# A change to a kernel

A Trainium2 kernel in raw Bass. Each change is traced through the code before it is run; then its result is given, and at the end why.

## The inputs

The reference program's inputs, by name, type and shape:

~~~text
L0_attn_hidden_states: float32 [1, 2048, 1024]
L0_attn_wq: float32 [1024, 1024]
L0_attn_bq: float32 [1024]
L0_attn_wk: float32 [1024, 1024]
L0_attn_bk: float32 [1024]
L0_attn_wv: float32 [1024, 1024]
L0_attn_bv: float32 [1024]
L0_attn_wl: float32 [1024, 1024]
L0_attn_bl: float32 [1024]
L0_ffn_w1: float32 [2752, 1024]
L0_ffn_w2: float32 [2752, 1024]
L0_ffn_w3: float32 [1024, 2752]
~~~

## The kernel

This version passes the check below. Parts that the changes do not touch are left out, as marked.

~~~python
from contextlib import ExitStack
import numpy as np
import concourse.bass as bass
from concourse import mybir
F32 = mybir.dt.float32
F16 = mybir.dt.float16
I32 = mybir.dt.int32
I8 = mybir.dt.int8
ALU = mybir.AluOpType
ACT = mybir.ActivationFunctionType
AX = mybir.AxisListType
ALL_MAX = bass.bass_isa.ReduceOp.max
P = 128
QUAD = 32
BANK = 512
# ... lines 16 to 19 left out
BLOCK = 64
# ... lines 21 to 25 left out
LEVELS = len(NF4) - 1
# ... lines 27 to 45 left out
        self.sem, self.base, self.off = sem, 0, 0
# ... lines 47 to 53 left out
def layer(nc, x, wq, bq, wk, bk, wv, bv, w1, w2, w3, out):
    TOK, E = x.shape[-2:]
    FF = w1.shape[0]
    HD = QUAD
    HEADS = E // HD
    C = E // P
    T = TOK // P
    SB = TOK // BANK
    ST_BLOCK = BANK // P
    FT = FF // P
    REST = FF - FT * P
    NB = E // BLOCK
    HALVES = E // BANK
    GROUP = 2
# ... lines 68 to 71 left out
    with ExitStack() as whole:
        def sem(name):
            return whole.enter_context(nc.semaphore(name))
        def keep(name, shape, dt=F32):
            return whole.enter_context(nc.sbuf_tensor(name, shape, dt))
        bank = whole.enter_context(nc.psum_tensor("bank", [P, 8, BANK], F32))
        ident = keep("ident", [P, P])
# ... lines 79 to 103 left out
        with nc.Block() as block:
            @block.sync
            def _(sp):
                both(attend_sync, feed_sync, sp)
            @block.gpsimd
            def _(pool):
                both(attend_gpsimd, feed_gpsimd, pool)
            @block.vector
            def _(dve):
                both(attend_vector, feed_vector, dve)
            @block.scalar
            def _(act):
                both(attend_scalar, feed_scalar, act)
            @block.tensor
            def _(pe):
                both(attend_tensor, feed_tensor, pe)
def attention(nc, g):
    C, T, E, NB, FT, REST, HEADS, HD, ST_BLOCK = (g[k] for k in "C T E NB FT REST HEADS HD ST_BLOCK".split())
    bank, ident, sem = g["bank"], g["ident"], g["sem"]
# ... lines 123 to 131 left out
    with ExitStack() as mine:
        def sb(name, shape, dt=F32):
            return mine.enter_context(nc.sbuf_tensor(name, shape, dt))
# ... lines 135 to 138 left out
        LOADS = 8
# ... lines 140 to 146 left out
        TURN = 6
        w_in = [[sem(f"w_in{m}_{k}") for k in range(LOADS)] for m in range(3)]
# ... lines 149 to 155 left out
        w_turned = sem("w_turned")
        w_hi_done = sem("w_hi_done")
        w_lo_done = sem("w_lo_done")
# ... lines 159 to 167 left out
        held = sem("held")
        def load_x(sp, n, slot):
            sp.dma_start(x_nat[:, slot], x_dram[bass.ds(n * P, P), :]).then_inc(x_in[slot], 16)
        def load_res(sp, n):
            sp.dma_start(x_res[:], x_dram[bass.ds(n * P, P), :]).then_inc(res_in, 16)
        def moments(dve, rows, part, mv, ve, ready):
            for h in range(2):
                last = nc.vector.bn_stats(part[:, h], rows[:, h * BANK:(h + 1) * BANK])
            seq.mark(last)
            seq.wait(dve)
            dve.sem_inc(held, 1)
# ... lines 179 to 181 left out
        def norm_stats(dve, n, slot, loaded):
            dve.wait_ge(x_in[slot], 16 * loaded)
# ... lines 184 to 187 left out
        def norm_apply(dve, n, slot):
            dve.wait_ge(rstd_ready, n + 1)
            nc.vector.tensor_scalar(x_nat[:, slot], x_nat[:, slot], mean_var[:, 0:1], rstd[:, 0:1],
                                    ALU.subtract, ALU.mult).then_inc(normed, 1)
        def turn(rows, done):
            for h in range(2):
                for c in range(4 * h, 4 * h + 4):
                    last = nc.tensor.transpose(bank[:, TURN + h, (c % 4) * P:(c % 4 + 1) * P], rows[:, c * P:(c + 1) * P], ident[:])
                last.then_inc(done, 1)
        def split_hi(act, n, hi, turned, hi_done):
            for h in range(2):
                act.wait_ge(turned, 2 * n + h + 1)
                nc.scalar.activation(hi[:, 4 * h:4 * h + 4].rearrange("p c s -> p (c s)"), bank[:, TURN + h],
                                     ACT.Copy, scale=X_SCALE).then_inc(hi_done, 1)
        def split_lo(dve, n, lo, hi, hi_done, lo_done):
            for h in range(2):
                dve.wait_ge(hi_done, 2 * n + h + 1)
                nc.vector.scalar_tensor_tensor(lo[:, 4 * h:4 * h + 4].rearrange("p c s -> p (c s)"), bank[:, TURN + h], X_SCALE,
                                               hi[:, 4 * h:4 * h + 4].rearrange("p c s -> p (c s)"),
                                               ALU.mult, ALU.subtract).then_inc(lo_done, 1)
        RING = 4
        FILLS = C * 2
        PART = C // LOADS
# ... lines 211 to 213 left out
        with (nc.sbuf_tensor("w_raw1", [P, C, E], F32) as w_raw1, nc.sbuf_tensor("w_raw2", [P, C, E], F32) as w_raw2,
# ... lines 215 to 218 left out
            def _(sp):
                for m in range(3):
                    rows = w_qkv[m].rearrange("(t p) d -> p t d", p=P)
                    for k in range(LOADS):
                        part = slice(k * PART, (k + 1) * PART)
                        sp.dma_start(w_raw[m][:, part], rows[:, part]).then_inc(w_in[m][k], 16)
                sp.wait_ge(w_turned, FILLS)
                load_x(sp, 0, 0)
                load_x(sp, 1, 1)
                for m in range(3):
                    sp.dma_start(bias[:, m], b_qkv[m].rearrange("(o n) -> o n", o=1).to_broadcast([P, E])).then_inc(bias_in, 16)
            @block.gpsimd
            def _(pool):
                pool.memset(ident[:], 0.0).then_inc(consts_set, 1)
# ... lines 233 to 247 left out
            def _(dve):
                def look(m, k):
                    dve.wait_ge(w_in[m][k], 16)
# ... lines 251 to 270 left out
                for m in range(3):
                    dve.wait_ge(scale_set, m + 1)
                    for f in range(FILLS):
                        n = m * FILLS + f
                        c, half = f // 2, f % 2
                        dst = (slice(None), m, c, slice(half * BANK, half * BANK + BANK))
                        dve.wait_ge(w_hi_done, n + 1)
                        nc.vector.scalar_tensor_tensor(wT_lo[dst], bank[:, n % RING], w_scale[:, m:m + 1], wT_hi[dst],
                                                       ALU.mult, ALU.subtract).then_inc(w_lo_done, 1)
# ... lines 280 to 288 left out
                dve.wait_ge(lo_looked, 3 * C)
                nc.vector.tensor_reduce(lo_sum[:, 0:1], lo_sums[:], AX.X, ALU.max).then_inc(lo_sum_ready, 1)
            @block.scalar
            def _(act):
                def look_at_lo(q):
                    act.wait_ge(w_lo_done, 2 * q + 2)
# ... lines 295 to 298 left out
                for m in range(3):
                    act.wait_ge(scale_set, m + 1)
                    for f in range(FILLS):
                        n = m * FILLS + f
                        c, half = f // 2, f % 2
                        act.wait_ge(w_turned, n + 1)
                        nc.scalar.activation(wT_hi[:, m, c, half * BANK:half * BANK + BANK], bank[:, n % RING],
                                             ACT.Copy, scale=w_scale[:, m:m + 1]).then_inc(w_hi_done, 1)
# ... lines 307 to 311 left out
            def _(pe):
                pe.wait_ge(consts_set, 5 + LEVELS)
                for m in range(3):
                    for k in range(LOADS):
                        pe.wait_ge(w_in[m][k], 16)
                    for f in range(FILLS):
                        n = m * FILLS + f
                        c, half = f // 2, f % 2
                        if n >= RING:
                            pe.wait_ge(w_lo_done, n - RING + 1)
                        for j in range(BANK // P):
                            t = half * (BANK // P) + j
                            last = nc.tensor.transpose(bank[:, n % RING, j * P:(j + 1) * P],
                                                       w_raw[m][:, t, c * P:(c + 1) * P], ident[:])
                        last.then_inc(w_turned, 1)
# ... lines 327 to 369 left out
        PROJ_RING = 4
# ... lines 371 to 374 left out
        LOOP = (T - 4) // 2
# ... lines 376 to 383 left out
        def middle_steps(eng, step, feed):
# ... lines 385 to 387 left out
            step(T - 2, 0, None)
            step(T - 1, 1, None, normalize=False, feed=feed)
        def last_steps(step, feed):
            step(T, 0, None, project=False, normalize=False, feed=feed)
            step(T + 1, 1, None, project=False, normalize=False, attend=False, feed=feed)
        IN_LOOP = (5, 4)
        assert FT == 2 + 3 * LOOP + 1 and REST
        def looks(n, u, it):
# ... lines 396 to 398 left out
            tiles = {0: (0,), 1: (1,), T - 2: (FT - 1, FT)}.get(n, ())
            return [(tile, m, tile * 3 + m, P if tile < FT else REST) for tile in tiles for m in range(3)]
        def sync(sp, feed):
            def load_ff(tile, m, j, rows):
                first = tile * P
                sp.wait_ge(absmax_done, j + 1)
                if m == 2:
                    sp.sem_inc(held, 1)
                if m < 2:
                    sp.dma_start(ff_raw[0:rows], (w1, w2)[m][bass.ds(first, rows), :]).then_inc(ff_in, 16)
                else:
                    sp.dma_start(ff_raw[:, 0:C * rows].rearrange("p (t h) -> p t h", t=C),
                                 w3.rearrange("(t p) h -> p t h", p=P)[:, :, bass.ds(first, rows)]).then_inc(ff_in, 16)
            def step(n, u, it, project=True, normalize=True, attend=True, end=True, feed=None):
                todo = looks(n, u, it)
                if normalize and not (it is None and n + 2 >= T):
# ... lines 415 to 421 left out
                if feed and attend and not project:
# ... lines 423 to 426 left out
                    sp.wait_ge(x2_out, 32 * (T - ST_BLOCK + 1))
# ... lines 428 to 440 left out
                if end:
                    sp.wait_ge(x2_lo_done, 2 * n)
                    sp.sem_inc(held, 1)
                    for dram, part in ((x2_hi_dram, x2_hi), (x2_lo_dram, x2_lo)):
                        sp.dma_start(dram[bass.ds((n - 2) * P, P), :], part[:].rearrange("p c s -> p (c s)")).then_inc(x2_out, 16)
# ... lines 446 to 448 left out
            sp.sem_inc(x2_out, 32)
            all_steps(sp, step, feed)
            sp.wait_ge(x1_out, 16 * T)
            sp.wait_ge(x2_out, 32 * (T + 1))
# ... lines 453 to 469 left out
        def vector(dve, feed):
            def evacuate(n, u, m, h):
                i = 2 * m + h
                cols = slice(h * BANK, (h + 1) * BANK)
                dve.wait_ge(projected, 6 * n + i + 1)
                nc.vector.scalar_tensor_tensor(qkv[:, m, cols], bank[:, (6 * u + i) % PROJ_RING], un_scale[:, m:m + 1],
                                               bias[:, m, cols], ALU.mult, ALU.add).then_inc(evacuated, 1)
            def look_at(tile, m, j, rows):
                dve.wait_ge(ff_in, 16 * (j + 1))
                if m < 2:
                    part, blocks = slice(0, rows), NB
                else:
                    part, blocks = slice(0, P), C * rows // BLOCK
                if rows == P:
                    to = absmax[:].rearrange("p t m b -> p (t m b)")[:, bass.ds(j * NB, NB)]
                else:
                    to = absmax[part, tile, m, 0:NB] if m < 2 else absmax[:, tile, m, 0::P // rows]
                nc.vector.tensor_reduce(to, ff_raw[part, 0:blocks * BLOCK].rearrange("p (b e) -> p b e", e=BLOCK),
                                        AX.X, ALU.max, apply_absolute_value=True).then_inc(absmax_done, 1)
            def step(n, u, it, project=True, normalize=True, attend=True, end=True, feed=None):
# ... lines 490 to 525 left out
                if attend:
# ... lines 527 to 529 left out
                    nc.vector.tensor_tensor(probs[:], scores, row_max[:].unsqueeze(2).to_broadcast([P, QUAD, HEADS]),
                                            ALU.subtract).then_inc(centered, 1)
                    if feed:
                        next(feed)
                if end:
                    dve.wait_ge(rstd2_ready, n - 1)
                    dve.wait_ge(x1_out, 16 * (n - 1))
                    nc.vector.tensor_scalar(x_res[:], x_res[:], mean_var2[:, 0:1], rstd2[:, 0:1],
                                            ALU.subtract, ALU.mult).then_inc(normed2, 1)
# ... lines 539 to 576 left out
                if it is not None or n + 2 < T:
# ... lines 578 to 583 left out
            dve.sem_inc(absmax_done, 1)
            dve.sem_inc(x2_lo_done, 2)
            dve.wait_ge(consts_set, 5 + LEVELS)
# ... lines 587 to 590 left out
        def scalar(act, feed):
            def place(diag, compact, done):
                for rows in quadrants:
                    last = nc.scalar.activation(diag[rows, :, rows], compact[rows].rearrange("p (t h) -> p t h", h=HEADS), ACT.Copy)
                last.then_inc(done, 1)
# ... lines 596 to 625 left out
        def tensor(pe, feed):
            def project_one(n, u, it, m, with_lo, between=None):
                for h in range(2):
                    i = 2 * m + h
                    to = bank[:, (6 * u + i) % PROJ_RING]
                    cols = slice(h * BANK, (h + 1) * BANK)
# ... lines 632 to 634 left out
                    for c in range(C):
                        passes.append((xT_hi[:, u, c], wT_hi[:, m, c, cols]))
                        if with_lo:
                            passes.append((xT_hi[:, u, c], wT_lo[:, m, c, cols]))
                        passes.append((xT_lo[:, u, c], wT_hi[:, m, c, cols]))
                    skip = len(passes) * 2 // 3 if with_lo else len(passes) // 2
                    slots = 2 * len(passes) - skip
                    for j, (x, w) in enumerate(passes):
                        ins = nc.tensor.matmul(to, x, w, start=j == 0, stop=j == len(passes) - 1)
                        if j == len(passes) - 1:
                            ins.then_inc(projected, 1)
                        slot = h * len(passes) + j - skip
                        if between and slot >= 0:
                            between(slot * QUAD // slots, (slot + 1) * QUAD // slots)
            def step(n, u, it, project=True, normalize=True, attend=True, end=True, feed=None,
                         with_lo=False):
                def score(first, last):
                    if first == 0:
# ... lines 653 to 656 left out
                    for t in range(first, last):
                        ins = nc.tensor.matmul(scores[:, t], q_diag[:, t], kT[:, t], start=True, stop=True)
                    if last == QUAD:
                        ins.then_inc(scores_done, 1)
                def mix(first, last):
                    if first == 0:
                        pe.wait_ge(p_placed, n)
                        pe.wait_ge(v_ready, n)
                    for t in range(first, last):
                        ins = nc.tensor.matmul(context[:, t], p_diag[:, t], vT[:, t], start=True, stop=True)
                    if last == QUAD:
# ... lines 668 to 671 left out
                elif attend:
                    score(0, QUAD)
                if normalize:
# ... lines 675 to 677 left out
                    turn(x_nat[:, 1 - u], x_turned)
                if project:
                    project_one(n, u, it, 1, with_lo)
                if end:
# ... lines 682 to 686 left out
                    turn(x_res[:], x2_turned)
                if project:
                    project_one(n, u, it, 2, with_lo, mix if attend else None)
                elif attend:
# ... lines 691 to 705 left out
            last_steps(step, feed)
        return sync, gpsimd, vector, scalar, tensor, ff_raw, x1_out, x2_out
def feed_forward(nc, g):
    C, T, E, NB, FT, REST, SB, HALVES, GROUP, ST_BLOCK = (g[k] for k in "C T E NB FT REST SB HALVES GROUP ST_BLOCK".split())
    bank, ident, sem = g["bank"], g["ident"], g["sem"]
    absmax, compare_bias, power = (g[k] for k in "absmax compare_bias power".split())
    top, top_all, pow2, inv_pow2, w_scale, un_scale = (g[k] for k in "top top_all pow2 inv_pow2 w_scale un_scale".split())
# ... lines 713 to 719 stand in the diff
    WINDOWS = 6
    STEP_STARTS = (0, 17, 34, 50, 66, 78, 6 * LEVELS)
    with ExitStack() as mine:
# ... lines 723 to 738 stand in the diff
        acc = sb("acc", [P, T, E])
        spare = g["ff_raw"]
        squares = spare[:, 0:(FT + 1) * 2 * NB].rearrange("p (t m b) -> p t m b", m=2, b=NB)
        norms = spare[:, (FT + 1) * 2 * NB:][:, 0:(FT + 1) * 2].rearrange("p (t m) -> p t m", m=2)
        norm_prod = spare[:, (FT + 1) * 2 * (NB + 1):][:, 0:FT + 1]
        seq = Count(sem("scale_seq"))
        inv_ready = sem("inv_ready")
        ff_max = sem("ff_max")
        ff_max_all = sem("ff_max_all")
        ff_floor = sem("ff_floor")
        ff_root = sem("ff_root")
# ... lines 750 to 764 stand in the diff
        hidden_done = [sem("hidden_done0"), sem("hidden_done1")]
        h_hi_done = sem("h_hi_done")
        h_lo_done = [sem("h_lo_done0"), sem("h_lo_done1")]
        down_read = [sem("down_read0"), sem("down_read1")]
        down_done = [sem("down_done0"), sem("down_done1")]
# ... lines 770 to 776 stand in the diff
            m, ahead = UNIT[v]
            rows, cols = rows_of(m, size)
            if size == P:
                part = table[:].rearrange("p t m b -> p (t m b)")[:, bass.ds((r * 2 + ahead) * (3 * NB) + m * NB, NB)]
            else:
                part = table[0:rows, r * 2 + ahead, m, 0:NB] if m < 2 else table[:, r * 2 + ahead, m, 0::P // size]
            return part.unsqueeze(2).to_broadcast([rows, cols // BLOCK, BLOCK])
        def rounds(eng, body):
            with eng.Fori(0, ROUNDS - 2) as r:
                body(r, FULL)
            body(ROUNDS - 2, (P, P, P, REST))
            body(ROUNDS - 1, (P, REST, 0, 0))
        def size_of(v, sizes):
            return sizes[UNIT[v][1]] if v < len(UNIT) else 0
        def steps_of(w, sizes):
            steps = [divmod(at, LEVELS) for at in range(STEP_STARTS[w], STEP_STARTS[w + 1])]
            return [(AHEAD + v, k) for v, k in steps if size_of(AHEAD + v, sizes)]
        FULL = (P, P, P, P)
        first_units = [[(v, k) for k in range(LEVELS)] for v in range(AHEAD)]
        def portion(steps, i, n):
# ... lines 797 to 825 stand in the diff
                    if w + 1 < WINDOWS and size_of(v, sizes):
# ... lines 827 to 832 stand in the diff
                    sp.dma_start(part[:, tiles].rearrange("p t c s -> p t (c s)"),
                                 dram.rearrange("(t p) f -> p t f", p=P)[:, tiles]).then_inc(x2_in[b], 16)
            for v in range(2):
                load(0, v, P)
            yield
            load_tokens(0)
            yield
            load(0, 2, P)
# ... lines 841 to 852 stand in the diff
        def gpsimd(pool):
# ... lines 854 to 868 stand in the diff
                pool.wait_ge(h_hi_done, tile * SB + sb_ + 1)
                nc.gpsimd.tensor_tensor(hT_lo[0:rows, p, cols], hidden[0:rows, par], hT_hi[0:rows, p, cols],
# ... lines 871 to 877 stand in the diff
                    v = AHEAD + w
                    if w + 1 < WINDOWS and size_of(v + 1, sizes):
# ... lines 880 to 885 stand in the diff
                            times_absmax(r, v, size_of(v, sizes))
                        hidden_lo(r, w // 2, w % 2 * 2 + 1, sizes[w // 2])
                    else:
                        for i in range(T // 2):
                            add_down(r, (w - 4) * (T // 2) + i)
                        if size_of(v, sizes):
                            times_absmax(r, v, size_of(v, sizes))
            pool.sem_inc(summed, 2)
            pool.wait_ge(ff_max, 1)
            nc.gpsimd.partition_all_reduce(top_all[:], top[:], P, ALL_MAX).then_inc(ff_max_all, 1)
            pool.wait_ge(inv_ready, 1)
            divide(0, 0, P)
            pool.wait_ge(ff_floor, 1)
            nc.gpsimd.tensor_tensor(top_all[:, 3:4], pow2[:, 3:4], power[:, 1:2], ALU.pow).then_inc(ff_root, 1)
            divide(0, 1, P)
            yield
# ... lines 902 to 910 stand in the diff
            def compare(r, steps, sizes):
                for v, k in steps:
                    size = size_of(v, sizes)
                    rows, cols = rows_of(UNIT[v][0], size)
                    unit = r * 6 + v
# ... lines 916 to 930 stand in the diff
                act.wait_ge(h_lo_done[par], tile * 2 + sb_ // 2 + 1)
                nc.scalar.activation(hidden[0:rows, par], bank[0:rows, GATE + par], ACT.Silu,
                                     scale=un_scale[0:rows, 0:1]).then_inc(silu_done, 1)
            def hidden_hi(r, p, sb_, rows):
                tile, par = r * 2 + p, sb_ % 2
                act.wait_ge(hidden_done[par], tile * 2 + sb_ // 2 + 2)
                nc.scalar.activation(hT_hi[0:rows, p, sb_ * BANK:(sb_ + 1) * BANK], hidden[0:rows, par], ACT.Copy).then_inc(h_hi_done, 1)
            def drain(r, st):
                act.wait_ge(down_done[1], r * T + st + 1)
                act.wait_ge(summed, r * T + st + 1)
                nc.scalar.activation(down_part[:, st % 2], down_bank(st, 1), ACT.Copy,
                                     scale=un_scale[:, 2:3]).then_inc(down_read[1], 1)
            def body(r, sizes):
                for w in range(WINDOWS):
                    v = AHEAD + w
                    steps, turn = steps_of(w, sizes), size_of(v - 1, sizes)
                    if w < 4:
                        compare(r, portion(steps, 0, 4), sizes)
                        if w > 0:
                            hidden_hi(r, (w - 1) // 2, (w - 1) % 2 * 2 + 1, sizes[(w - 1) // 2])
# ... lines 951 to 957 stand in the diff
                        silu(r, w // 2, w % 2 * 2 + 1, sizes[w // 2])
                        continue
                    tiles = T // 2
                    for i in range(tiles):
                        compare(r, portion(steps, i, tiles), sizes)
                        if w == 4 and i == 1:
# ... lines 964 to 970 stand in the diff
            yield
            compare(0, first_units[0][5:7], FULL)
            yield
            compare(0, first_units[0][7:9], FULL)
# ... lines 975 to 984 stand in the diff
            for b in range(SB):
                tiles = slice(b * ST_BLOCK, (b + 1) * ST_BLOCK)
                act.dma_start(acc[:, tiles], x1_dram.rearrange("(t p) e -> p t e", p=P)[:, tiles]).then_inc(acc_in, 16)
            compare(0, first_units[2][6:], FULL)
            rounds(act, body)
        def vector(dve):
            V = nc.vector
            def sum_steps(r, steps, sizes):
                for v, k in steps:
                    rows, cols = rows_of(UNIT[v][0], size_of(v, sizes))
                    unit = r * 6 + v
                    total = bank[0:rows, SUM:SUM + 2].rearrange("p b n -> p (b n)")[:, 0:cols]
                    dve.wait_ge(sign_set, unit * LEVELS + k + 1)
                    part = signs[0:rows, ring(v, k), 0:cols]
                    dve.wait_ge(sign_used, unit * LEVELS + SIGN_RING + k)
                    if k == 0:
                        V.tensor_scalar(total, part, HALF_STEP[0], None, ALU.mult).then_inc(sign_used, 1)
# ... lines 1002 to 1019 stand in the diff
                if rows == P:
                    dve.wait_ge(up_done, tile * SB + sb_ + 1)
                up = bank[0:rows, UP + par] if rows == P else bank[rows:2 * rows, GATE + par]
                V.scalar_tensor_tensor(hidden[0:rows, par], up, un_scale[0:rows, 1:2], hidden[0:rows, par],
                                       ALU.mult, ALU.mult).then_inc(hidden_done[par], 1)
            def then(ins):
                seq.mark(ins)
                seq.wait(dve)
            def look_at_scales():
                for m in range(3):
                    then(V.tensor_reduce(top[:, m:m + 1], absmax[:, :, m], AX.XY, ALU.max))
                then(V.tensor_tensor(squares, absmax[:, :, 0:2], absmax[:, :, 0:2], ALU.mult))
                then(V.tensor_reduce(norms, squares, AX.X, ALU.add))
                then(V.tensor_tensor(norm_prod, norms[:, :, 0], norms[:, :, 1], ALU.mult))
                V.tensor_reduce(top[:, 3:4], norm_prod, AX.X, ALU.max).then_inc(ff_max, 1)
            def invert(first, last):
                tiles = slice(first, last)
                V.reciprocal(inv_absmax[:, tiles], inv_absmax[:, tiles]).then_inc(inv_ready, 1)
            def first_reciprocals():
                then(V.tensor_scalar(inv_absmax[:], absmax[:], TINY, None, ALU.max))
                invert(0, 2)
            def floor_scales():
                dve.wait_ge(ff_max_all, 1)
                V.tensor_scalar(pow2[:], top_all[:], TINY, None, ALU.max).then_inc(ff_floor, 1)
            def set_scales():
                dve.wait_ge(ff_root, 1)
                then(V.tensor_copy(pow2[:, 3:4], top_all[:, 3:4]))
                then(V.tensor_scalar(pow2[:].bitcast(I32), pow2[:].bitcast(I32), EXPONENT_BITS, None, ALU.bitwise_and))
                then(V.reciprocal(inv_pow2[:], pow2[:]))
                then(V.tensor_scalar(w_scale[:, 0:3], inv_pow2[:, 0:3], 2.0 ** 14, None, ALU.mult))
                for m in range(3):
                    last = V.tensor_scalar(absmax[:, :, m], absmax[:, :, m], w_scale[:, m:m + 1], None, ALU.mult)
                last.then_inc(scaled, 1)
            def set_un_scales():
                then(V.tensor_scalar(un_scale[:, 0:2], pow2[:, 0:2], 2.0 ** -14 / X_SCALE, None, ALU.mult))
                then(V.tensor_scalar(un_scale[:, 1:2], un_scale[:, 1:2], inv_pow2[:, 3:4], 2.0 ** -2, ALU.mult, ALU.mult))
                then(V.tensor_scalar(un_scale[:, 2:3], pow2[:, 2:3], pow2[:, 3:4], 2.0 ** (2 - 14), ALU.mult, ALU.mult))
            def add_down(r, st):
                dve.wait_ge(acc_in, 16 * SB)
                dve.wait_ge(down_done[0], r * T + st + 1)
                V.scalar_tensor_tensor(acc[:, st, 0:BANK], down_bank(st, 0), un_scale[:, 2:3], acc[:, st, 0:BANK],
# ... lines 1061 to 1073 stand in the diff
                    tiles = T // 2
# ... lines 1075 to 1087 stand in the diff
            yield
            floor_scales()
            yield
            set_scales()
            sum_steps(0, first_units[0][:3], FULL)
            yield
            set_un_scales()
            sum_steps(0, first_units[0][3:6], FULL)
            invert(2, FT // 2)
            yield
            sum_steps(0, first_units[0][6:8], FULL)
            yield
            yield
            invert(FT // 2, FT + 1)
            sum_steps(0, first_units[0][8:], FULL)
# ... lines 1103 to 1131 stand in the diff
                pe.wait_ge(x2_in[sb_], 32)
                pe.wait_ge(hidden_done[par], tile * 2 + sb_ // 2 + 1)
                if p == 0 and sb_ < 2:
                    for h in range(HALVES):
                        pe.wait_ge(down_read[h], r * T + 1 + sb_)
                if rows < P:
                    products = ((0, GATE, gate_done, 2 * rows),)
                else:
                    products = ((0, GATE, gate_done, P), (1, UP, up_done, P))
# ... lines 1141 to 1147 stand in the diff
                        nc.tensor.matmul(dst, hi, x2T_hi[:, toks, c], start=c == 0, stop=False)
                        nc.tensor.matmul(dst, hi, x2T_lo[:, toks, c], start=False, stop=False)
                        last = nc.tensor.matmul(dst, lo, x2T_hi[:, toks, c], start=False, stop=c == C - 1)
                    last.then_inc(done, 1)
            def down(r, st, rows):
                toks = slice(st * P, (st + 1) * P)
# ... lines 1154 to 1164 stand in the diff
                        nc.tensor.matmul(dst, hT_hi[k, p, toks], w3T_hi[k, p, cols], start=p == 0, stop=False)
                        nc.tensor.matmul(dst, hT_hi[k, p, toks], w3T_lo[k, p, cols], start=False, stop=False)
# ... lines 1167 to 1191 stand in the diff
        "L0_ffn_w1", "L0_ffn_w2", "L0_ffn_w3"]
def kernel(**inputs):
    import concourse.bacc as bacc
    from concourse.bass_utils import run_bass_kernel_spmd
    nc = bacc.Bacc("TRN2", target_bir_lowering=False, num_devices=1)
    arrays, args = {}, []
    for name in _INS:
# ... lines 1199 to 1206 left out
~~~

## The check

Each version is built for the chip and then run in the instruction-level simulator with its race detector on. The run must end, and the outputs must be finite and agree with the reference within bounds. A version can fail by a data race, a semaphore race, a deadlock, NaN or inf, wrong values, a read of memory that it has not written, or a refusal by the build. The simulator fills memory that was never written with NaN and refuses most reads of bytes that still belong to an earlier tile.

## Change 1, to the kernel above

~~~diff
--- before.py
+++ after.py
@@ -713,7 +713,9 @@
     x1_dram, x2_hi_dram, x2_lo_dram, out = (g[k] for k in "x1_dram x2_hi_dram x2_lo_dram out".split())
     w1, w2, w3 = g["w1"], g["w2"], g["w3"]
     out_dram = out.rearrange("a s e -> (a s) e")
-    SUM, GATE, UP, TURN = 0, 2, 4, 6
+    SUM, GATE, UP, DOWN = 0, 2, 4, 6
+    DOWN_SETS = ((DOWN, DOWN + 1), (GATE, UP), (GATE + 1, UP + 1))
+    SLOTS = 3
     ROUNDS = (FT + 1) // GROUP
     UNIT = ((0, 0), (1, 0), (0, 1), (1, 1), (2, 0), (2, 1), (0, 2), (1, 2), (0, 3))
     AHEAD = 3
@@ -723,16 +725,16 @@
         def sb(name, shape, dt=F32):
             return mine.enter_context(nc.sbuf_tensor(name, shape, dt))
         inv_absmax = sb("inv_absmax", [P, FT + 1, 3, NB])
-        codes = sb("codes", [P, 2, E])
         w12T_hi = sb("w12T_hi", [P, 2, 2, C, P], F16)
         w12T_lo = sb("w12T_lo", [P, 2, 2, C, P], F16)
         w3T_hi = sb("w3T_hi", [P, 2, E], F16)
         w3T_lo = sb("w3T_lo", [P, 2, E], F16)
         hT_hi = sb("hT_hi", [P, 2, SB * BANK], F16)
         hidden = sb("hidden", [P, 2, BANK])
-        w_nat = sb("w_nat", [P, 2, E])
+        hT_lo = sb("hT_lo", [P, 2, SB * BANK], F16)
         signs = sb("signs", [P, SIGN_RING, E], I8)
-        hT_lo = sb("hT_lo", [P, 2, SB * BANK], F16)
+        w_nat = sb("w_nat", [P, SLOTS, E])
+        half = sb("half", [P, 2, E], F16)
         down_part = sb("down_part", [P, 2, BANK])
         x2T_hi = sb("x2T_hi", [P, T, C, P], F16)
         x2T_lo = sb("x2T_lo", [P, T, C, P], F16)
@@ -750,15 +752,15 @@
         scaled = sem("scaled")
         x2_in = [sem(f"x2_in{b}") for b in range(SB)]
         acc_in = sem("acc_in")
-        w_in = [sem("ffw_in0"), sem("ffw_in1")]
+        w_in = [sem(f"ffw_in{i}") for i in range(SLOTS)]
         divided = sem("divided")
         held = sem("held3")
         sign_set = sem("sign_set")
         sign_used = sem("sign_used")
         rounded = sem("rounded")
-        w_turned = sem("ffw_turned")
-        w_hi_done = sem("ffw_hi_done")
-        w_lo_done = sem("ffw_lo_done")
+        half_hi_done = sem("half_hi_done")
+        half_lo_done = sem("half_lo_done")
+        w_ready = sem("ffw_ready")
         gate_done = sem("gate_done")
         up_done = sem("up_done")
         silu_done = sem("silu_done")
@@ -770,7 +772,7 @@
         summed = sem("summed")
         stored = sem("stored")
         def down_bank(st, h):
-            return bank[:, (GATE, UP)[h] + st % 2]
+            return bank[:, DOWN_SETS[st % 3][h]]
         def rows_of(m, size):
             return (size, E) if m < 2 else (P, C * size)
         def per_block(table, r, v, size):
@@ -797,29 +799,50 @@
             return steps[i * len(steps) // n:(i + 1) * len(steps) // n]
         def ring(v, k):
             return (LEVELS * v + k) % SIGN_RING
-        def split_parts(w12T, w3T, m, par, h, size):
-            if m == 1 and size < P:
-                return (w12T[:, par, 0, 4 * h:4 * h + 4, size:2 * size],
-                        bank[:, TURN + h].rearrange("p (c s) -> p c s", s=P)[:, :, 0:size])
-            if m < 2:
-                return (w12T[:, par, m, 4 * h:4 * h + 4, 0:size],
-                        bank[:, TURN + h].rearrange("p (c s) -> p c s", s=P)[:, :, 0:size])
-            return w3T[0:size, par, h * BANK:(h + 1) * BANK], bank[0:size, TURN + h]
+        def part_of(tensor, v, size, slot):
+            m, _ = UNIT[v]
+            rows, cols = rows_of(m, size)
+            if m < 2 or size == P:
+                return tensor[0:rows, slot]
+            return tensor[:, slot].rearrange("p (t h) -> p t h", t=C)[:, :, 0:size]
+        def codes_of(v, size):
+            m, _ = UNIT[v]
+            rows, cols = rows_of(m, size)
+            if m < 2 or size == P:
+                return w_nat[0:rows, v % SLOTS]
+            return w_nat[:, v % SLOTS, 0:cols].rearrange("p (t h) -> p t h", t=C)
         def sync(sp):
             def load(r, v, size):
                 m, ahead = UNIT[v]
                 rows, cols = rows_of(m, size)
-                unit, slot = r * 6 + v, v % 2
+                unit, slot = r * 6 + v, v % SLOTS
                 first = (r * 2 + ahead) * P
-                if v >= 2:
-                    sp.wait_ge(sign_set, (unit - 1) * LEVELS)
-                    if m == 2:
-                        sp.sem_inc(held, 1)
+                if v >= SLOTS:
+                    sp.wait_ge(half_lo_done, unit - SLOTS + 1)
+                    sp.sem_inc(held, 1)
                 if m < 2:
                     sp.dma_start(w_nat[0:rows, slot], (w1, w2)[m][bass.ds(first, rows), :]).then_inc(w_in[slot], 16)
                 else:
                     sp.dma_start(w_nat[:, slot, 0:cols].rearrange("p (t h) -> p t h", t=C),
                                  w3.rearrange("(t p) h -> p t h", p=P)[:, :, bass.ds(first, size)]).then_inc(w_in[slot], 16)
+            def turn(r, v, size):
+                m, ahead = UNIT[v]
+                rows, par, unit = rows_of(m, size)[0], ahead % 2, r * 6 + v
+                if m < 2:
+                    if v >= AHEAD:
+                        sp.wait_ge(hidden_done[1], (r * 2 + ahead - 2) * 2 + 3)
+                        sp.sem_inc(held, 1)
+                    first = size if m == 1 and size < P else 0
+                    to = [w[:, par, 0 if first else m, :, first:first + size] for w in (w12T_hi, w12T_lo)]
+                else:
+                    for h in range(HALVES):
+                        sp.wait_ge(down_done[h], r * T + 1)
+                        sp.sem_inc(held, 1)
+                    to = [w[:, par].rearrange("p (c s) -> p c s", s=P) for w in (w3T_hi, w3T_lo)]
+                for i, done in enumerate((half_hi_done, half_lo_done)):
+                    sp.wait_ge(done, unit + 1)
+                    sp.sem_inc(held, 1)
+                    sp.dma_start_transpose(to[i], half[0:rows, i]).then_inc(w_ready, 16)
             def body(r, sizes):
                 for w in range(WINDOWS):
                     v = AHEAD + 1 + w
@@ -827,6 +850,8 @@
                         load(r, v, size_of(v, sizes))
                     elif w + 1 == WINDOWS and sizes[3]:
                         load(r + 1, AHEAD, sizes[3])
+                    if size_of(AHEAD + w - 1, sizes):
+                        turn(r, AHEAD + w - 1, size_of(AHEAD + w - 1, sizes))
             def load_tokens(b):
                 tiles = slice(b * ST_BLOCK, (b + 1) * ST_BLOCK)
                 for part, dram in ((x2T_hi, x2_hi_dram), (x2T_lo, x2_lo_dram)):
@@ -841,12 +866,14 @@
             for b in range(1, SB - 1):
                 load_tokens(b)
             yield
+            turn(0, 0, P)
             load(0, 3, P)
             yield
             load_tokens(SB - 1)
+            turn(0, 1, P)
             rounds(sp, body)
             for st in range(T):
-                sp.wait_ge(down_read[0], (ROUNDS - 1) * T + st + 3)
+                sp.wait_ge(down_read[0], (ROUNDS - 1) * T + st + 4)
                 sp.wait_ge(summed, (ROUNDS - 1) * T + st + 1 + 2)
                 sp.dma_start(out_dram[st * P:(st + 1) * P, :], acc[:, st]).then_inc(stored, 16)
             sp.wait_ge(stored, 16 * T)
@@ -854,15 +881,19 @@
             def divide(r, v, size):
                 m, _ = UNIT[v]
                 rows, cols = rows_of(m, size)
-                slot = v % 2
-                pool.wait_ge(w_in[slot], (r * 3 + v // 2 + 1) * 16)
+                slot = v % SLOTS
+                pool.wait_ge(w_in[slot], (r * (6 // SLOTS) + v // SLOTS + 1) * 16)
                 part = w_nat[0:rows, slot, 0:cols].rearrange("p (b e) -> p b e", e=BLOCK)
                 nc.gpsimd.tensor_tensor(part, part, per_block(inv_absmax, r, v, size), ALU.mult).then_inc(divided, 1)
             def times_absmax(r, v, size):
                 rows, cols = rows_of(UNIT[v][0], size)
                 pool.wait_ge(sign_used, (r * 6 + v + 1) * LEVELS + SIGN_RING)
-                part = codes[0:rows, v % 2, 0:cols].rearrange("p (b e) -> p b e", e=BLOCK)
+                part = w_nat[0:rows, v % SLOTS, 0:cols].rearrange("p (b e) -> p b e", e=BLOCK)
                 nc.gpsimd.tensor_tensor(part, part, per_block(absmax, r, v, size), ALU.mult).then_inc(rounded, 1)
+            def low_half(r, v, size):
+                pool.wait_ge(half_hi_done, r * 6 + v + 1)
+                nc.gpsimd.tensor_tensor(part_of(half, v, size, 1), codes_of(v, size), part_of(half, v, size, 0),
+                                        ALU.subtract).then_inc(half_lo_done, 1)
             def hidden_lo(r, p, sb_, rows):
                 tile, par = r * 2 + p, sb_ % 2
                 cols = slice(sb_ * BANK, (sb_ + 1) * BANK)
@@ -871,7 +902,7 @@
                                         ALU.subtract).then_inc(h_lo_done[par], 1)
             def add_down(r, st):
                 pool.wait_ge(acc_in, 16 * SB)
-                pool.wait_ge(down_read[1], r * T + st + 3)
+                pool.wait_ge(down_read[1], r * T + st + 4)
                 nc.gpsimd.tensor_tensor(acc[:, st, BANK:], acc[:, st, BANK:], down_part[:, st % 2], ALU.add).then_inc(summed, 1)
             def body(r, sizes):
                 for w in range(WINDOWS):
@@ -880,6 +911,8 @@
                         divide(r, v + 1, size_of(v + 1, sizes))
                     elif w + 1 == WINDOWS and sizes[3]:
                         divide(r + 1, AHEAD, sizes[3])
+                    if size_of(v - 1, sizes):
+                        low_half(r, v - 1, size_of(v - 1, sizes))
                     if w < 4:
                         hidden_lo(r, w // 2, w % 2 * 2, sizes[w // 2])
                         if size_of(v, sizes):
@@ -902,9 +935,12 @@
             pool.wait_ge(scaled, 1)
             times_absmax(0, 0, P)
             yield
-            for v in range(1, AHEAD):
-                divide(0, v + 1, P)
-                times_absmax(0, v, P)
+            divide(0, 2, P)
+            low_half(0, 0, P)
+            times_absmax(0, 1, P)
+            divide(0, 3, P)
+            low_half(0, 1, P)
+            times_absmax(0, 2, P)
             pool.wait_ge(inv_ready, 3)
             rounds(pool, body)
         def scalar(act):
@@ -916,15 +952,14 @@
                     if k == 0:
                         act.wait_ge(divided, unit + 1)
                     act.wait_ge(sign_used, unit * LEVELS + k + 1)
-                    nc.scalar.activation(signs[0:rows, ring(v, k), 0:cols], w_nat[0:rows, v % 2, 0:cols], ACT.Sign,
+                    nc.scalar.activation(signs[0:rows, ring(v, k), 0:cols], w_nat[0:rows, v % SLOTS, 0:cols], ACT.Sign,
                                          scale=COMPARE[k][0], bias=compare_bias[0:rows, k:k + 1]).then_inc(sign_set, 1)
-            def turned_hi(r, v, size):
-                m, ahead = UNIT[v]
-                par = ahead % 2
-                for h in range(HALVES):
-                    act.wait_ge(w_turned, (r * 6 + v) * HALVES + h + 1)
-                    dst, src = split_parts(w12T_hi, w3T_hi, m, par, h, size)
-                    nc.scalar.activation(dst, src, ACT.Copy).then_inc(w_hi_done, 1)
+            def high_half(r, v, size):
+                unit = r * 6 + v
+                act.wait_ge(rounded, unit + 1)
+                if v > 0:
+                    act.wait_ge(w_ready, unit * 32)
+                nc.scalar.activation(part_of(half, v, size, 0), codes_of(v, size), ACT.Copy).then_inc(half_hi_done, 1)
             def silu(r, p, sb_, rows):
                 tile, par = r * 2 + p, sb_ % 2
                 act.wait_ge(gate_done, tile * SB + sb_ + 1)
@@ -951,7 +986,7 @@
                         compare(r, portion(steps, 1, 4), sizes)
                         silu(r, w // 2, w % 2 * 2, sizes[w // 2])
                         if turn:
-                            turned_hi(r, v - 1, turn)
+                            high_half(r, v - 1, turn)
                         compare(r, portion(steps, 2, 4), sizes)
                         hidden_hi(r, w // 2, w % 2 * 2, sizes[w // 2])
                         compare(r, portion(steps, 3, 4), sizes)
@@ -964,7 +999,7 @@
                             hidden_hi(r, 1, SB - 1, sizes[1])
                         drain(r, (w - 4) * tiles + i)
                         if i == tiles // 2 - 1 and turn:
-                            turned_hi(r, v - 1, turn)
+                            high_half(r, v - 1, turn)
             compare(0, first_units[0][:2], FULL)
             yield
             compare(0, first_units[0][2:5], FULL)
@@ -975,10 +1010,10 @@
             yield
             compare(0, first_units[0][9:], FULL)
             compare(0, first_units[1][:8], FULL)
-            turned_hi(0, 0, P)
+            high_half(0, 0, P)
             compare(0, first_units[1][8:], FULL)
             yield
-            turned_hi(0, 1, P)
+            high_half(0, 1, P)
             compare(0, first_units[2][:6], FULL)
             act.wait_ge(g["x1_out"], 16 * T)
             act.wait_ge(g["x2_out"], 32 * (T + 1))
@@ -1002,18 +1037,8 @@
                         continue
                     to = total
                     if k == LEVELS - 1:
-                        to = codes[0:rows, v % 2, 0:cols]
-                        if v >= 2:
-                            dve.wait_ge(w_turned, (unit - 1) * HALVES)
+                        to = w_nat[0:rows, v % SLOTS, 0:cols]
                     V.scalar_tensor_tensor(to, part, HALF_STEP[k], total, ALU.mult, ALU.add).then_inc(sign_used, 1)
-            def turned_lo(r, v, size):
-                m, ahead = UNIT[v]
-                par = ahead % 2
-                for h in range(HALVES):
-                    dve.wait_ge(w_hi_done, (r * 6 + v) * HALVES + h + 1)
-                    hi, src = split_parts(w12T_hi, w3T_hi, m, par, h, size)
-                    lo, _ = split_parts(w12T_lo, w3T_lo, m, par, h, size)
-                    V.tensor_tensor(lo, src, hi, ALU.subtract).then_inc(w_lo_done, 1)
             def hidden_value(r, p, sb_, rows):
                 tile, par = r * 2 + p, sb_ % 2
                 dve.wait_ge(silu_done, tile * SB + sb_ + 1)
@@ -1061,13 +1086,10 @@
                                        ALU.mult, ALU.add).then_inc(down_read[0], 1)
             def body(r, sizes):
                 for w in range(WINDOWS):
-                    v = AHEAD + w
-                    steps, turn = steps_of(w, sizes), size_of(v - 1, sizes)
+                    steps = steps_of(w, sizes)
                     if w < 4:
                         sum_steps(r, portion(steps, 0, 2), sizes)
                         hidden_value(r, w // 2, w % 2 * 2, sizes[w // 2])
-                        if turn:
-                            turned_lo(r, v - 1, turn)
                         sum_steps(r, portion(steps, 1, 2), sizes)
                         hidden_value(r, w // 2, w % 2 * 2 + 1, sizes[w // 2])
                         continue
@@ -1075,13 +1097,11 @@
                     for i in range(tiles):
                         add_down(r, (w - 4) * tiles + i)
                         sum_steps(r, portion(steps, i, tiles), sizes)
-                        if i == tiles // 2 - 1 and turn:
-                            turned_lo(r, v - 1, turn)
             look_at_scales()
             for i in range(2):
                 dve.sem_inc(hidden_done[i], 1)
                 dve.sem_inc(h_lo_done[i], 1)
-                dve.sem_inc(down_read[i], 2)
+                dve.sem_inc(down_read[i], 3)
             dve.sem_inc(sign_used, SIGN_RING)
             yield
             first_reciprocals()
@@ -1103,29 +1123,13 @@
             yield
             sum_steps(0, first_units[1][:8], FULL)
             yield
-            turned_lo(0, 0, P)
             sum_steps(0, first_units[1][8:12], FULL)
             yield
             sum_steps(0, first_units[1][12:], FULL)
             yield
-            turned_lo(0, 1, P)
             sum_steps(0, first_units[2], FULL)
             rounds(dve, body)
         def tensor(pe):
-            def turn(r, v, size):
-                m, _ = UNIT[v]
-                unit, slot = r * 6 + v, v % 2
-                pe.wait_ge(rounded, unit + 1)
-                pe.wait_ge(w_lo_done, unit * HALVES)
-                for h in range(HALVES):
-                    for c in range(4 * h, 4 * h + 4):
-                        if m < 2:
-                            last = nc.tensor.transpose(bank[:, TURN + h, c % 4 * P:c % 4 * P + size],
-                                                       codes[0:size, slot, c * P:(c + 1) * P], ident[0:size, 0:size])
-                        else:
-                            last = nc.tensor.transpose(bank[0:size, TURN + h, c % 4 * P:(c % 4 + 1) * P],
-                                                       codes[:, slot, c * size:(c + 1) * size], ident[:])
-                    last.then_inc(w_turned, 1)
             def gate_up(r, p, sb_, rows):
                 tile, par = r * 2 + p, sb_ % 2
                 toks = slice(sb_ * ST_BLOCK, (sb_ + 1) * ST_BLOCK)
@@ -1141,7 +1145,7 @@
                 for m, to, done, outs in products:
                     if sb_ == 0:
                         units = 2 * p + m + 1 if rows == P else 2 * p + 2
-                        pe.wait_ge(w_lo_done, (r * 6 + units) * HALVES)
+                        pe.wait_ge(w_ready, (r * 6 + units) * 32)
                     dst = bank[0:outs, to + par]
                     for c in range(C):
                         hi, lo = w12T_hi[:, p, m, c, 0:outs], w12T_lo[:, p, m, c, 0:outs]
@@ -1154,11 +1158,14 @@
                 if st % ST_BLOCK == 0:
                     sb_ = st // ST_BLOCK
                     pe.wait_ge(h_lo_done[sb_ % 2], (r * 2 + 1) * 2 + sb_ // 2 + 2)
-                if st < 2:
-                    pe.wait_ge(hidden_done[st], (r * 2 + 1) * 2 + 3)
+                if st in (1, 2):
+                    pe.wait_ge(hidden_done[st - 1], (r * 2 + 1) * 2 + 3)
                 for h in range(HALVES):
                     cols = slice(h * BANK, (h + 1) * BANK)
-                    pe.wait_ge(down_read[h], r * T + st + 1)
+                    if st >= 3:
+                        pe.wait_ge(down_read[h], r * T + st + 1)
+                    elif st == 0:
+                        pe.wait_ge(down_read[h], r * T + 3)
                     for p in range(GROUP):
                         k = slice(0, rows[p])
                         dst = down_bank(st, h)
@@ -1167,25 +1174,13 @@
                         last = nc.tensor.matmul(dst, hT_lo[k, p, toks], w3T_hi[k, p, cols], start=False, stop=p == GROUP - 1)
                     last.then_inc(down_done[h], 1)
             def body(r, sizes):
-                for w in range(WINDOWS):
-                    v = AHEAD - 1 + w
-                    size = size_of(v, sizes)
-                    if w < 4:
-                        gate_up(r, w // 2, w % 2 * 2, sizes[w // 2])
-                        if size:
-                            turn(r, v, size)
-                        gate_up(r, w // 2, w % 2 * 2 + 1, sizes[w // 2])
-                        continue
-                    if w == 4:
-                        pe.wait_ge(w_lo_done, (r * 6 + 6) * HALVES)
-                    for i in range(T // 2):
-                        down(r, (w - 4) * (T // 2) + i, sizes[0:GROUP])
-                        if i == T // 4 - 1 and size:
-                            turn(r, v, size)
-            turn(0, 0, P)
-            pe.wait_ge(w_lo_done, HALVES)
-            yield
-            turn(0, 1, P)
+                for w in range(4):
+                    gate_up(r, w // 2, w % 2 * 2, sizes[w // 2])
+                    gate_up(r, w // 2, w % 2 * 2 + 1, sizes[w // 2])
+                pe.wait_ge(w_ready, (r * 6 + 6) * 32)
+                for st in range(T):
+                    down(r, st, sizes[0:GROUP])
+            yield
             rounds(pe, body)
         return sync, gpsimd, vector, scalar, tensor
 _INS = ["L0_attn_hidden_states", "L0_attn_wq", "L0_attn_bq", "L0_attn_wk", "L0_attn_bk", "L0_attn_wv", "L0_attn_bv",
~~~

### Trace

1. Hunks in order.
- Constants: `TURN` becomes `DOWN` (banks 6, 7). `DOWN_SETS` gives three pairs, (6,7), (2,4), (3,5); `SLOTS = 3`.
- Buffers: `codes` goes, `w_nat` gets three slots, `half` [P,2,E] fp16 is new.
- Semaphores: three `w_in`; `half_hi_done`, `half_lo_done`, `w_ready` replace the turn semaphores.
- `down_bank` indexes by `st % 3`; `part_of` and `codes_of` replace `split_parts`.
- sync: slot `v % SLOTS`, load gate on `half_lo_done`, new `turn` with two DMA transposes, calls in `body` and in the lead-in, store gate +4.
- gpsimd: slots, in-place `times_absmax` on `w_nat`, new `low_half`, `add_down` gate +4, reordered lead-in.
- scalar: `high_half` replaces `turned_hi`.
- vector: final sum goes to `w_nat`, `turned_lo` goes, `down_read` starts at 3.
- tensor: `turn` goes, `gate_up` and `down` wait on `w_ready` and changed `down_read` gates, loop flattened.

2. Sizes. `codes` gave 2*1024*4 = 8192 bytes per partition. The third `w_nat` slot takes 4096 and `half` takes 2*1024*2 = 4096. The net change is zero, so space is unaffected.

3. Constants. The assertion `FT == 2 + 3 * LOOP + 1` ties FT to T. The six windows end at `6 * LEVELS`; the printed 78 before it fits LEVELS = 15. A round covers six units, and `6 % 3 == 0`, so unit v = 6 of round r has the same slot as v = 0 of round r+1. The `w_in` target `r * 2 + v // 3 + 1` gives 16, 16, 16 for v = 0, 1, 2 and 32 for v = 3, each on its slot's semaphore. These agree.

4. Is the transpose legal? `half[0:rows, i]` is fp16 in SBUF, the target is SBUF, and the issuer is SP. The Trainium skill (DMA: Bandwidth & Descriptors) asks for HWDGE, a 2-byte dtype, SBUF as destination and partitions in multiples of 16. Full tiles use 128. The slicing `0::P // rows` against `C * rows // BLOCK` needs REST to be a divisor such as 32 or 64, also a multiple of 16. All printed transposes come from SP, so two transposing streams do not meet here. The builder method `dma_start_transpose` itself is not shown, which leaves a little doubt.

5. Does the transpose give the old layout? For w1, `to` is [P, C, size] and the source row s, column c*128+p goes to `w12T[p, .., c, s]`, which is what the removed PE transposes produced. For w3, source `half[p, t*128+h]` goes to `w3T[h, t*128+p]`, as before. With REST, `part_of` spreads h into strides of 128; the unused columns hold older written data and land in rows of `w3T` that `k = slice(0, rows[p])` leaves out. Closed.

6. Reuse of `half`. `high_half` for unit u waits `w_ready >= u * 32`. The transposes of unit u are issued only after `half_hi_done >= u + 1`, so at that wait only 2u transposes exist, and 32u means all landed. The sharing of one semaphore by two DMAs is therefore harmless. `low_half` follows through `half_hi_done`. Closed.

7. Reuse of `w_nat`. `load(0,3)` overwrites slot 0 after `half_lo_done >= 1`. `low_half(0,0)` was the last reader and had waited for `half_hi_done`, the other reader. The final `sum_steps` writes slot v only after `sign_set` covers k = 14, so no compare still reads it. Closed.

8. Lead-in on SP. `turn(0,0)` waits for `half_hi_done >= 1` and `half_lo_done >= 1`. ACT signals the first after `rounded >= 1`; Pool signals the second after `divide(0,2)`, fed by `load(0,2)`, which SP issued earlier. `high_half(0,1)` needs `w_ready >= 32`, from `turn(0,0)`. Within the feed code this order works. How attention segments interleave on SP and Pool is in left-out lines and cannot be decided. Yield counts per engine are unchanged.

9. SP `body`, round 0. The calls are `turn(r, AHEAD + w - 1)`: w = 0 turns v = 2, w = 1 v = 3, w = 2 v = 4, w = 3 v = 5, w = 4 v = 6, w = 5 v = 7.
- v = 2: no gate below AHEAD.
- v = 3, UNIT (1,1): waits `hidden_done[1] >= (1 - 2) * 2 + 3 = 1`, met by the initial increment.
- v = 4, UNIT (2,0), m = 2: takes the else branch, `sp.wait_ge(down_done[h], r * T + 1)`, that is `down_done[0] >= 1` and `down_done[1] >= 1`.

10. Who raises `down_done` to 1? The only increments printed are `last.then_inc(done...)`-style ones in `down`: `last.then_inc(down_done[h], 1)`. Is there an initial increment? The DVE preamble increments `hidden_done`, `h_lo_done`, `down_read` and `sign_used`, not `down_done`; Pool increments `summed`. The readers confirm a start of zero: `add_down` waits `down_done[0], r * T + st + 1` and `drain` waits `down_done[1], r * T + st + 1`, so value 1 means that `down(0, 0)` has finished. An initial 1 would let them read before the product exists.

11. When can PE run `down(0, 0)`? PE `body` has `pe.wait_ge(w_ready, (r * 6 + 6) * 32)` before the `for st in range(T)` loop. In round 0 that is 192, twelve transposes, units 0 to 5. SP has issued units 0 to 3 when it reaches `turn(0, 4)`, so `w_ready` is at most 128. SP is blocked by the wait that precedes both `dma_start_transpose` calls, and SP alone issues them.

12. Can something else release it? `w_ready` has no other incrementer, and `down_done` has none outside `down`. PE cannot pass 192, SP cannot pass `down_done >= 1`. The completed downs of the previous round would amount to r*T, which is 0 in round 0; the code asks for one more. In a middle round r = 5 with T tiles the same holds: 5T is reached, 5T+1 needs units of round 5. The cycle is independent of timing.

13. Remaining places. PSUM in `down`: st = 0 uses banks 6, 7 and waits `down_read >= r*T + 3`, the full previous round with start 3. st = 1 uses (2,4) after `hidden_done[0]`, st = 2 uses (3,5) after `hidden_done[1]`, each at its tile's last value `(2r+1)*2+3`. st = 3 waits `r*T + 4`, the read of st = 0. These close. `gate_up` at sb_ 0 and 1 in the next round keeps `down_read >= r*T + 1 + sb_`. With start 3, that covers reads only up to st = T-3+sb_ of the previous round. For T = 16 (an integral fit to `LOOP`) st = 15 uses (6,7), st = 14 uses (3,5), st = 13 uses (2,4). Gate 0 needs 13 read, value r*T - 2 + 3 = r*T + 1: met. Gate 1 needs 14 read, r*T + 2: met.

14. `turn(r, 2)` for r > 0 has no `hidden_done` gate although it overwrites `w12T[:, 1, 0]`. It waits for `half_hi_done >= 6r + 3`, signalled by ACT in window 0 after `silu(r, 0, 0)`, which needs `gate_done` of tile 2r. PE issued that product after all round r-1 products, and the skill's TensorE page says that matmuls complete in program order. Closed.

15. Weighing. Slots, banks, `half` and layouts close. The wait in `turn` for m = 2 is one down product too high, and it forms a cycle between SP and PE in the first round on every schedule. The forecast is a hang, with a builder refusal of the transpose as the minor alternative.

Verdict before the run: it deadlocks (chance of passing: 3 in 100).

### Result

The version deadlocked.

~~~text
DeadlockException: Deadlock detected!
simulate(): machine quiescent with 6 timeline(s) still parked — deadlock:
  Core 0: PE waits for SP, SP waits for PE.
  The program has branches, so an instruction said to be still to come may never run.
  Core 0: PE is stuck at I-8296 (EventSemaphore, just before kernel.py:1172): ffw_ready (Sem195) is 128 and must be >= 192. SP I-1058 (DmaTransposeAnt, kernel.py:845) adds 16 on each pass of its loop, and SP is stuck in that loop at I-1103; 31 more instructions would add to it.
  Core 0: SP is stuck at I-1103 (EventSemaphore, just after kernel.py:824): down_done0 (Sem206) is 0 and must be >= 1. PE I-8305 (Matmult, kernel.py:1174) would add 1, but comes 7 instructions after I-8296, where PE is stuck; 47 more instructions would add to it.
  Core 0: PL is stuck at I-9777 (FusedRegOps, just before kernel.py:887): ffw_in1 (Sem186) is 32 and must be >= 48. SP I-1053 (DMACopy, kernel.py:826) adds 16 on each pass of its loop, and SP is stuck in that loop at I-1103; 4 more instructions would add to it.
  Core 0: ACT is stuck at I-4515 (Activation, kernel.py:962): ffw_ready (Sem195) is 128 and must be >= 160. SP I-1058 (DmaTransposeAnt, kernel.py:845) adds 16 on each pass of its loop, and SP is stuck in that loop at I-1103; 31 more instructions would add to it.
  Core 0: DVE is stuck at I-3064 (RegisterAlu, just before kernel.py:1041): sign_set (Sem190) is 103 and must be >= 104. ACT I-4181 (Activation, kernel.py:955) adds 1 on each pass of its loop, and ACT is stuck in that loop at I-4515; 224 more instructions would add to it.
~~~

## Trying a fix

Steps 9 to 12 found it: SP needs down_done0 at 1 and PE needs ffw_ready at 192, stuck at 128. The gate takes down_read, r*T+3. A hidden second cycle, between ACT drain(2) and Pool low_half in window 4, is mended too.

~~~diff
--- before.py
+++ after.py
@@ -837,5 +837,5 @@
                 else:
                     for h in range(HALVES):
-                        sp.wait_ge(down_done[h], r * T + 1)
+                        sp.wait_ge(down_read[h], r * T + 3)
                         sp.sem_inc(held, 1)
                     to = [w[:, par].rearrange("p (c s) -> p c s", s=P) for w in (w3T_hi, w3T_lo)]
@@ -999,5 +999,5 @@
                             hidden_hi(r, 1, SB - 1, sizes[1])
                         drain(r, (w - 4) * tiles + i)
-                        if i == tiles // 2 - 1 and turn:
+                        if i == 0 and turn:
                             high_half(r, v - 1, turn)
             compare(0, first_units[0][:2], FULL)
~~~

With three initial increments, r*T+3 means that every down product of earlier rounds was read, so w3T is free. Pool calls low_half before its add_down loop, while drain(2) needs summed at r*T+3, one add of this round. Calling high_half after the first drain breaks that cycle, in window 5 too: drain(8) needs seven adds, and eight are done. Races in later rounds, never yet reached, remain the main risk. Chance of passing: 85 in 100.

The patched version passed the check.

The run confirms that both edits together pass the check; neither was tested alone, and the patched version was not run on a chip. They cure the fault: the transposes stay on SP, gated by reads that PE has already made possible. `high_half` now follows the first drain in windows 4 and 5, not the fourth. Pool's body, with `low_half` after some adds, was another place to mend.

## Why change 1 failed

A wait that guards reuse may count only work that can finish without the waiter: here the earlier rounds' products, as `down_done` starts at zero and `down` alone raises it. Before the change the turns stood in PE's own queue behind the earlier round's products, so `w3T` needed no such count.

The second rule concerns a new wait in a loop body: it must not precede, in its engine's queue, increments that its producer needs before it can meet that wait. The old ACT step `turned_hi` waited for PE's turns and handed on to DVE's `turned_lo`; Pool only fed that chain, through `rounded`, and had no step waiting for `turned_hi` ahead of its adds.

A chip would hang too: these are plain semaphore waits.

The trace in hindsight. The forecast was right, and steps 9 to 12 decided it; they hold. The trace is incomplete: after finding the SP cycle it never ran Pool's `body` in window 4, so step 15's list of what closes leaves out the Pool and ACT cycle, which the patched version removes. That cycle is read from the code; no run reported it. Step 13's T = 16 is called "an integral fit to `LOOP`"; it follows better from the four token blocks, each of 512 tokens, that the gate windows take for each tile. Step 4's REST "such as 32 or 64" and step 3's LEVELS rested on inference. The failing run settles that the build accepts `dma_start_transpose`, and step 8's doubt about the lead-in: every engine got past it. Later rounds were left unsettled by that run; the patched version's pass covers them.

To carry over. When work moves to another engine's queue, check that each reuse wait counts the last use of the old contents, and that this use can finish without the waiter. It may belong to this round: `turn` for v = 6 rightly waits for this round's `hidden_done[1]`. Then walk every engine's loop body for a new wait placed ahead of increments its producer needs before it can meet that wait.
